# A change to a kernel

A Trainium2 kernel in raw Bass. Each change is traced through the code before it is run; then its result is given, and at the end why.

## The inputs

From the reference program:

~~~python
kernel_name = 'mk_gnn_ffn_d1_gnn_r16_9cabc9'
~~~

The reference program's inputs, by name, type and shape:

~~~text
x: float32 [625, 1024]
src: int32 [10625]
dst: int32 [10625]
L0_gnn_W_self0: float32 [1024, 1024]
L0_gnn_W_neigh0: float32 [1024, 1024]
L0_gnn_b0: float32 [1024]
L0_gnn_W_self1: float32 [1024, 1024]
L0_gnn_W_neigh1: float32 [1024, 1024]
L0_gnn_b1: float32 [1024]
L0_ffn_gate_w: float32 [8, 1024]
L0_ffn_experts_gate_up: float32 [8, 2816, 1024]
L0_ffn_experts_down: float32 [8, 1024, 1408]
L0_ffn_shared_gate_w: float32 [176, 1024]
L0_ffn_shared_up_w: float32 [176, 1024]
L0_ffn_shared_down_w: float32 [1024, 176]
L0_ffn_shared_expert_gate_w: float32 [1, 1024]
~~~

## The kernel

This version passes the check below. Parts that the changes do not touch are left out, as marked.

~~~python
import numpy as np
import concourse.bass as bass
from concourse import mybir
from contextlib import ExitStack, contextmanager
F32 = mybir.dt.float32
F32R = mybir.dt.float32r
F16 = mybir.dt.float16
I32 = mybir.dt.int32
ALU = mybir.AluOpType
ACT = mybir.ActivationFunctionType
AX = mybir.AxisListType
N = 625
TP = 125
NT = 5
D = 1024
KC = 8
NE = 8
NEDGE = 10625
EC = NEDGE // TP
GE = 5
NG = EC // GE
RING = 15
HW = 314
IC = 11
NB = 5
YROWS = 2 * N + NB * 128
UNIT = 2048
NRAW = 4
NHL = 2
SW = 362
EPS = 1e-5
class Counter:
    def __init__(self, sem, step=1):
        self.sem, self.step, self.n = sem, step, 0
    def now(self):
        return (self.sem, self.n)
class Engine:
    def __init__(self, sem, kind):
        self.main = Counter(sem)
        self.kind = kind
        self.ops = []
        self.top = self.ops
        self.seen = {}
        self.regs = None
    def wait(self, *tokens):
        for sem, n in tokens:
            if n > self.seen.get(id(sem), 0):
                self.seen[id(sem)] = n
                self.ops.append(lambda e, s=sem, v=n: e.wait_ge(s, v))
    def run(self, fn):
        self.ops.append(fn)
    def do(self, fn, counter=None):
        c = counter or self.main
        c.n += c.step
        self.ops.append(lambda e, s=c.sem, k=c.step: fn(e).then_inc(s, k))
        return (c.sem, c.n)
    def then(self, fn):
        self.wait(self.do(fn))
    @contextmanager
    def branch(self, cond):
        outer, seen = self.ops, dict(self.seen)
        self.ops = []
        yield
        outer.append((cond, self.ops))
        self.ops, self.seen = outer, seen
    @contextmanager
    def when(self, x, b):
        if b == 0:
            yield
        else:
            with self.branch(lambda: self.regs[x] > 128 * b):
                yield
    def replay(self, e):
        def go(ops):
            for op in ops:
                if isinstance(op, tuple):
                    cond, body = op
                    with e.If(cond()):
                        go(body)
                else:
                    op(e)
        go(self.top)
def build(nc, x, src, dst, b0, b1, wn0, ws0, wn1, ws1, sgu, sd, wgu, wd, out):
    ctx = ExitStack()
    with ctx:
        def sem(name):
            return ctx.enter_context(nc.semaphore(name))
        def sb(name, shape, dt):
            return ctx.enter_context(nc.sbuf_tensor(name, shape, dt))
# ... lines 90 to 94 left out
        ones = sb("ones", [128, 128], F32)
        before = sb("before", [128, NE, NE], F32)
        stm = sb("stm", [128, NE, NE], F32)
        start = sb("start", [128, NE], F32)
        starti = sb("starti", [128, NE], I32)
# ... lines 100 to 122 left out
        sc = sb("sc", [128, NT, NE], F32)
        eg = sb("eg", [128, NT], F32)
        sw = sb("sw", [128, NT], F32)
        cnt = sb("cnt", [128, NT, NE], F32)
        sel = sb("sel", [128, NT, NE], F32)
        sel16 = sb("sel16", [128, NT, NE], F16)
        wt = sb("wt", [128, NT, NE], F32)
        total = sb("total", [128, NE], F32)
        pos = sb("pos", [128, NT, NE], F32)
        posm = sb("posm", [128, NT, NE], F32)
# ... lines 133 to 143 left out
        ne = sb("ne", [128, NE], I32)
        idx = sb("idx", [128, NE * NB], I32)
        raw = [sb(f"raw{i}", [128, UNIT], F32) for i in range(NRAW)]
        wh = [sb(f"wh{i}", [128, UNIT], F32R) for i in range(NHL)]
        wl = [sb(f"wl{i}", [128, UNIT], F32R) for i in range(NHL)]
        base = (nc.sbuf_base + 31) // 32 * 32
        def at(name, shape, dt, offset):
            return nc.alloc_sbuf_tensor_at(name, shape, dt, offset=base + offset)
        R1, R2, RA, XR, RX = 0, 40960, 81920, 107520, 128000
        hTh = at("hTh", [128, KC, 640], F32R, R1)
        hTl = at("hTl", [128, KC, 640], F32R, R1 + 20480)
        z2h = at("z2h", [128, NT, D], F32R, R1)
        z2l = at("z2l", [128, NT, D], F32R, R1 + 20480)
        x1 = at("x1", [128, NT, D], F32, R2)
        h1 = at("h1", [128, NT, D], F32, R2 + 20480)
        zh = at("zh", [128, KC, NT, 128], F32R, R2)
        zl = at("zl", [128, KC, NT, 128], F32R, R2 + 20480)
        yTh = at("yTh", [128, KC, 640], F32R, R2)
        yTl = at("yTl", [128, KC, 640], F32R, R2 + 20480)
        x2Th = at("x2Th", [128, KC, 640], F32R, R2)
        x2Tl = at("x2Tl", [128, KC, 640], F32R, R2 + 20480)
        ath = at("ath", [128, NT, 640], F32R, RA)
        atl = at("atl", [128, NT, 640], F32R, RA + 12800)
        an = at("an", [128, NT, 640], F32, XR)
        srci = at("srci", [128, EC], I32, XR + 16384)
        dsti = at("dsti", [128, EC], I32, XR + 16736)
        xres = at("xres", [128, NT, D], F32, XR)
        onehot = [at("ohA", [128, 10, 2, 640], F16, RA), at("ohB", [128, 4, 2, 640], F16, XR + 4096),
                  at("ohC", [128, 1, 2, 640], F16, RX)]
        ohs = [t[:, i, 0, :] for t, n in zip(onehot, (10, 4, 1)) for i in range(n)]
        ohd = [t[:, i, 1, :] for t, n in zip(onehot, (10, 4, 1)) for i in range(n)]
        r32 = [at(f"r32{i}", [128, 640], F32, RX + 2560 * i) for i in range(2)]
        b1t = at("b1t", [1, D], F32, RX + 5120)
        x2 = [at(f"x2{i}", [128, D], F32, RX + 4096 * i) for i in range(2)]
        hsTh = at("hsTh", [128, 2, 640], F32R, RA)
        hsTl = at("hsTl", [128, 2, 640], F32R, RA + 5120)
        hs = at("hs", [128, NT, 176], F32, RA + 10240)
        sg = at("sg", [128, NT, 176], F32, R1 + 24576)
        Pm = at("Pm", [128, NT, 640], F16, R1 + 16384)
        gt = at("gt", [128, NT, NE, NE], F32, R1 + 35584)
        eq = at("eq", [128, NT, NE, NE], F32, R1 + 36864)
        XTh = at("XTh", [128, NB, KC, 128], F32R, R1)
        XTl = at("XTl", [128, NB, KC, 128], F32R, R1 + 20480)
        eTh = at("eTh", [128, NB, IC, 128], F32R, R2)
        eTl = at("eTl", [128, NB, IC, 128], F32R, R2 + 28160)
        Xg = [at(f"Xg{i}", [128, D], F32, 97280 + 4096 * i) for i in range(2)]
        yst = [at(f"yst{i}", [128, 512], F32, 107520 + 2048 * i) for i in range(3)]
        sl = [at(f"sl{i}", [128, 128], F32, 134144 + 512 * i) for i in range(NB)]
        he = [at(f"he{i}", [128, 128], F32, (105472 + 512 * i) if i < 4 else 136704) for i in range(NB)]
        Pl = at("Pl", [128, NT, 640], F16, 107520)
        gtl = at("gtl", [128, NT, NE, NE], F32, 107520)
        wh.append(at("wh2", [128, UNIT], F32R, 117760))
        wl.append(at("wl2", [128, UNIT], F32R, 125952))
        wh.append(at("wh3", [128, UNIT], F32R, R1))
        wl.append(at("wl3", [128, UNIT], F32R, R1 + 8192))
        acc = at("acc", [128, NT, D], F32, R1)
        ylo = at("ylo", [128, NT, D], F32, R1 + 20480)
        yhi = at("yhi", [128, NT, D], F32, R2)
        at("end", [128, 8], F32, RX + 9216)
        ps = ctx.enter_context(nc.psum_tensor("ps", [128, 4096], F32))
        def bank(k):
            return ps[:, 512 * k:512 * k + 512]
        x2d = nc.dram_tensor("x2d", [N, D], F32, kind="Internal").ap()
        yd = nc.dram_tensor("yd", [YROWS, D], F32, kind="Internal").ap()
        accd = nc.dram_tensor("accd", [N, D], F32, kind="Internal").ap()
        pe, act, dve, pool, sp = (Engine(sem(f"s_{n}"), k) for n, k in (
            ("pe", mybir.EngineType.PE), ("act", mybir.EngineType.Activation), ("dve", mybir.EngineType.DVE),
            ("pool", mybir.EngineType.Pool), ("sp", mybir.EngineType.SP)))
        def registers(eng, into, ap, top):
            eng.run(lambda e: into.extend(nc.values_load_multi_w_load_instructions(
                ap, engines=[eng.kind], min_val=0, max_val=top, bass_reorder=False)[1]))
        def dma_counter(name):
            return Counter(sem(name), 16)
        xt_ = "j p h -> p j h"
        x_t = x.rearrange("(j p) h -> p j h", p=TP)
        x2_t = x2d.rearrange("(j p) h -> p j h", p=TP)
        acc_t = accd.rearrange("(j p) h -> p j h", p=TP)
        out_t = out.rearrange("(j p) h -> p j h", p=TP)
        units = []
        for w in (wn0, ws0, wn1, ws1):
            for q in range(4):
                units.append((w[q // 2, q % 2] if len(w.shape) == 4 else w[q], 128, UNIT))
        units += [(sgu[0], 128, 4 * SW), (sgu[1], 128, 4 * SW), (sd, 128, UNIT)]
        U_SH = 16
        U_FF = 19
        for e in range(NE):
            units += [(wgu[e, c], 128, UNIT) for c in range(IC)]
            for half in range(2):
                units += [(wd[e, half, :, 2048 * d:min(2048 * d + 2048, 5632)], 128, min(2048, 5632 - 2048 * d))
# ... lines 233 to 237 left out
        def slot(u):
            if u == U_FF - 1:
                return 3
            return u % 2 if u < U_FF else (u - U_FF) % 3
        def lay_there(u):
            if u == U_FF - 1:
                return [last_z2[0]]
            if u == U_FF + 2:
                return [t_accd[0]]
            if u < U_FF + 2:
                last = u - 2 if u < U_FF else u - 3
            else:
                last = u - 3
            return [unit_done[last]] if last >= 0 else []
        def load(u):
            ap, p, n = units[u]
            if u >= NRAW:
                sp.wait(conv_hi[u - NRAW], conv_lo[u - NRAW])
            loaded[u] = sp.do(lambda e: e.dma_start(raw[u % NRAW][0:p, 0:n], ap), raw_dma[u % NRAW])
        def convert(u, rest=None):
            rest = rest or dve
            if u >= len(units):
                return
            assert u == next_conv[0]
            next_conv[0] += 1
            load_ahead(u)
            _, p, n = units[u]
            r, h, l = raw[u % NRAW], wh[slot(u)], wl[slot(u)]
            act.wait(loaded[u])
            act.wait(*lay_there(u))
            rest.wait(*lay_there(u))
            conv_hi[u] = act.do(lambda e: e.activation(h[0:p, 0:n], r[0:p, 0:n], ACT.Copy))
            rest.wait(loaded[u], conv_hi[u])
            conv_lo[u] = rest.do(lambda e: e.tensor_tensor(l[0:p, 0:n], r[0:p, 0:n], h[0:p, 0:n].bitcast(F32),
                                                          ALU.subtract))
        next_load = [0]
        def load_ahead(u):
            while next_load[0] <= min(u + NRAW - 1, len(units) - 1):
                if next_load[0] >= NRAW and next_load[0] - NRAW not in conv_lo:
                    break
                load(next_load[0])
                next_load[0] += 1
# ... lines 280 to 289 left out
        pool.do(lambda e: e.memset(zero16[:, :], 0.0))
        pool.do(lambda e: e.memset(before[:, :, :], 1.0))
        pool.do(lambda e: e.iota(tokid[:, :], [[TP, NT]], base=0, channel_multiplier=1,
                                 allow_small_or_imprecise_dtypes=True))
# ... lines 294 to 298 left out
        pool.do(lambda e: e.affine_select(out=tri[:, :], in_=tri[:, :], compare_op=ALU.is_gt, fill=0.0,
                                          base=0, pattern=[[1, 128]], channel_multiplier=-1))
        t_const = pool.do(lambda e: e.affine_select(out=before[:, :, :], in_=before[:, :, :], compare_op=ALU.is_gt,
                                                    fill=0.0, base=0, pattern=[[1, NE], [-1, NE]],
                                                    channel_multiplier=0))
        def layer_norm_stats(src_ap, j):
            for half in range(2):
                half_stats(src_ap, j, half)
            return layer_norm_deviation(j)
        def half_stats(src_ap, j, half):
            dve.do(lambda e: e.bn_stats(st[0:TP, j, half, :], src_ap[:, 512 * half:512 * half + 512]))
        def layer_norm_deviation(j):
            dve.wait(dve.main.now())
            dve.then(lambda e: e.bn_aggr(mv[0:TP, j, :], st[0:TP, j, :, :]))
            t = dve.do(lambda e: e.tensor_scalar(sd_[0:TP, j:j + 1], mv[0:TP, j, 1:2], EPS, None, ALU.add))
            act.wait(t)
            t = act.do(lambda e: e.activation(sd_[0:TP, j:j + 1], sd_[0:TP, j:j + 1], ACT.Sqrt))
            return t
        def layer_norm_apply(dst_ap, src_ap, j, t):
            dve.wait(t)
            dve.then(lambda e: e.reciprocal(rs[0:TP, j:j + 1], sd_[0:TP, j:j + 1]))
            return dve.do(lambda e: e.tensor_scalar(dst_ap, src_ap, mv[0:TP, j, 0:1], rs[0:TP, j:j + 1],
                                                    ALU.subtract, ALU.mult))
        free = {k: () for k in range(8)}
        def split_from_psum(hi_ap, lo_ap, p_ap, ready, banks):
            act.wait(ready)
            th = act.do(lambda e: e.activation(hi_ap, p_ap, ACT.Copy))
            dve.wait(ready, th)
            tl = dve.do(lambda e: e.tensor_tensor(lo_ap, p_ap, hi_ap.bitcast(F32), ALU.subtract))
            for k in banks:
                free[k] = (th, tl)
            return th, tl
        def turn(src_ap, j, hT, lT, banks=(6, 7)):
            for q, k in enumerate(banks):
                pe.wait(*free[k])
                pe.wait(t_const)
                def mm(e, q=q, k=k):
                    for i in range(4):
                        r = e.transpose(bank(k)[:, TP * i:TP * i + TP], src_ap[:, 128 * (4 * q + i):128 * (4 * q + i) + 128],
                                        ident[0:TP, 0:TP])
                    return r
# ... lines 340 to 370 left out
        def ends_to_tiles():
            def ends_of_groups(e):
                e.transpose(bank(5)[0:NG, 0:TP], first[0:TP, :], ident[0:TP, 0:TP])
                return e.transpose(bank(5)[0:NG, 128:128 + TP], last[0:TP, :], ident[0:TP, 0:TP])
            pe.wait(t_ends, *free[5])
            dve.wait(pe.do(ends_of_groups))
            dve.do(lambda e: e.tensor_reduce(ends[0:NG, 0:1], bank(5)[0:NG, 0:TP], AX.X, ALU.min))
            dve.then(lambda e: e.tensor_reduce(ends[0:NG, 1:2], bank(5)[0:NG, 128:128 + TP], AX.X, ALU.max))
            dve.then(lambda e: e.tensor_tensor(over[0:NG], ends[0:NG, :].unsqueeze(2).to_broadcast([NG, 2, 4]),
                                               thr[0:NG, :].unsqueeze(1).to_broadcast([NG, 2, 4]), ALU.is_ge))
            t_tiles.append(dve.do(lambda e: e.tensor_reduce(tiles[0:NG, :], over[0:NG], AX.X, ALU.add)))
        def tiles_to_row():
            def row_of_tiles(e):
                e.transpose(bank(5)[0:1, 256:256 + NG], tiles[0:NG, 0:1], ident[0:NG, 0:NG])
                return e.transpose(bank(5)[0:1, 256 + NG:256 + 2 * NG], tiles[0:NG, 1:2], ident[0:NG, 0:NG])
            pe.wait(*t_tiles)
            dve.wait(pe.do(row_of_tiles))
            t_win.append(dve.do(lambda e: e.tensor_copy(win[:, :], bank(5)[0:1, 256:256 + 2 * NG])))
            free[5] = tuple(t_win)
        oh_t, oh_read = {}, {}
        def one_hots(cs):
            for c in cs:
                if c >= RING:
                    dve.wait(oh_read[(c - RING) // GE])
                dve.do(lambda e, c=c: e.tensor_scalar(ohs[c % RING][0:TP, 0:626], iota[0:TP, 0:626],
                                                      srcf[0:TP, c:c + 1], None, ALU.is_equal))
                oh_t[c] = dve.do(lambda e, c=c: e.tensor_scalar(ohd[c % RING][0:TP, :], iota[0:TP, 0:640],
                                                                dstf[0:TP, c:c + 1], None, ALU.is_equal))
        def tokens_by_weights(u0, hT, lT, ready, evac, bias=None):
            pe.wait(*ready)
            for half in range(2):
                for kq in range(2):
                    u = u0 + 2 * half + kq
                    pe.wait(conv_hi[u], conv_lo[u])
                    for j in range(NT):
                        if kq == 0:
                            pe.wait(*free[j])
                        def mm(e, half=half, kq=kq, j=j, u=u):
                            if bias is not None and kq == 0:
# ... lines 410 to 430 left out
        def evac_z(half, j, t):
            z_t.extend(split_from_psum(zh[0:TP, 4 * half:4 * half + 4, j, :], zl[0:TP, 4 * half:4 * half + 4, j, :],
                                       bank(j)[0:TP, :].rearrange("p (a b) -> p a b", a=4), t, [j]))
# ... lines 434 to 442 left out
        for k in range(8):
            pe.wait(*free[k])
        def zero_banks(e):
            for k in range(7):
                r = e.matmul(bank(k), zero16[:, :], iota[:, 0:512], start=True, stop=False, skip_group_check=True)
            return r
        pe.do(zero_banks)
        def count(e, g, t):
            a0, a1 = 640 * t, 640 * t + 2 * HW
            for c in range(GE * g, GE * g + GE):
                a = a0
                while a < a1:
                    z = min(a1, (a // 512 + 1) * 512)
                    e.matmul(ps[:, a:z], ohd[c % RING][0:TP, 128 * t:128 * t + 128], ohs[c % RING][0:TP, a - a0:z - a0],
                             start=False, stop=False, skip_group_check=True)
                    a = z
# ... lines 459 to 466 left out
        def close_banks(e):
            for k in range(7):
                r = e.matmul(bank(k), zero16[:, :], iota[:, 0:512], start=False, stop=True, skip_group_check=True)
            return r
# ... lines 471 to 481 left out
        def own(o):
            u = 4 + o // 2
            ka = 2 * (o % 2)
            pe.wait(conv_hi[u], conv_lo[u], *free[ka], *free[ka + 1])
            def mm(e):
                for k in range(KC):
                    w0 = 1024 * (o % 2) + 128 * k
                    wv, wlv = (w[slot(u)][:, w0:w0 + 128] for w in (wh, wl))
                    for lhs, rhs in ((wv, hTh), (wv, hTl), (wlv, hTh)):
                        for q in range(2):
                            r = e.matmul(bank(ka + q)[:, 0:HW], lhs, rhs[:, k, HW * q:HW * q + HW],
                                         start=(k == 0 and lhs is wv and rhs is hTh), stop=False)
                return r
# ... lines 495 to 500 left out
            def mm(e):
                for s in range(NT):
                    a_, b_ = zh[0:TP, o, s, :], zl[0:TP, o, s, :]
                    for n, (lhs, rhs) in enumerate(((a_, ath), (a_, atl), (b_, ath))):
                        for q in range(2):
                            r = e.matmul(bank(ka + q)[:, 0:HW], lhs, rhs[0:TP, s, HW * q:HW * q + HW], start=False,
                                         stop=(s == NT - 1 and n == 2))
                return r
            t = pe.do(mm)
            p_ap = ps[:, 512 * ka:512 * ka + 1024].rearrange("p (q n) -> p q n", q=2)[:, :, 0:HW]
            def in_two(ap):
                return ap[:, 0:2 * HW].rearrange("p (q n) -> p q n", q=2)
# ... lines 513 to 523 left out
        for s, k in enumerate((4, 6, 2, 4, 6)):
            pe.wait(*free[k], *free[k + 1])
            def mm(e, s=s, k=k):
                for t in range(NT):
                    r = e.transpose(ps[0:TP, 512 * k + 128 * t:512 * k + 128 * t + 128], an[:, t, TP * s:TP * s + TP],
                                    ident[:, :])
                return r
# ... lines 531 to 544 left out
        def evac_z2(half, j, t):
            c = slice(512 * half, 512 * half + 512)
            z2_t.extend(split_from_psum(z2h[0:TP, j, c], z2l[0:TP, j, c], bank(j)[0:TP, :], t, [j]))
        tokens_by_weights(8, yTh, yTl, t_yT, evac_z2)
        res_t = {}
        def evac_self(half, j, t):
            c = slice(512 * half, 512 * half + 512)
            dve.wait(t, t_xr)
            t = dve.do(lambda e: e.tensor_tensor(xres[0:TP, j, c], bank(j)[0:TP, :], xres[0:TP, j, c], ALU.add))
            free[j] = (t,)
            res_t[half, j] = t
        pe.wait(t_b1)
# ... lines 557 to 560 left out
        def neighbours(j, half):
            k = half
            pe.wait(*free[k])
            c = slice(512 * half, 512 * half + 512)
            def mm(e):
                for s in range(NT):
                    a_, b_ = ath[0:TP, s, TP * j:TP * j + TP], atl[0:TP, s, TP * j:TP * j + TP]
                    for n, (lhs, rhs) in enumerate(((a_, z2h), (a_, z2l), (b_, z2h))):
                        r = e.matmul(bank(k)[0:TP, :], lhs, rhs[0:TP, s, c], start=(s == 0 and n == 0),
                                     stop=(s == NT - 1 and n == 2))
                return r
            t = pe.do(mm)
            dve.wait(t, res_t[half, j])
            t = dve.do(lambda e: e.tensor_tensor(xres[0:TP, j, c], bank(k)[0:TP, :], xres[0:TP, j, c], ALU.add))
            free[k] = (t,)
            dve.wait(t)
            half_stats(xres[0:TP, j, :], j, half)
        def norm_x2(j):
            t = layer_norm_deviation(j)
            if j >= 2:
                dve.wait(x2_sent[j - 2], x2_turned[j - 2])
            t = layer_norm_apply(x2[j % 2][0:TP, :], xres[0:TP, j, :], j, t)
            pool.wait(t)
            x2_sent[j] = pool.do(lambda e: e.dma_start(x2_t[:, j, :], x2[j % 2][0:TP, :]), s_x2[j % 2])
            return t
        def turn_x2(j, t):
            pe.wait(t)
            x2T_t[j] = turn(x2[j % 2][0:TP, :], j, x2Th, x2Tl)
            x2_turned[j] = pe.main.now()
        sh_t, lg_t, hs_t, hsT_t = {}, {}, {}, {}
        GB = (2, 3, 4, 5, 0)
        V = slice(0, TP)
        def shared_gate_up(j):
            k = GB[j]
            pe.wait(*x2T_t[j], *free[k])
            for u in (U_SH, U_SH + 1):
                pe.wait(conv_hi[u], conv_lo[u])
            def mm(e):
                o = bank(k)[V, 0:SW]
                for i in range(KC):
                    a_, b_ = (w[:, i, TP * j:TP * j + TP] for w in (x2Th, x2Tl))
                    s, c = slot(U_SH + i // 4), slice(SW * (i % 4), SW * (i % 4) + SW)
                    e.matmul(o, a_, wl[s][:, c], start=(i == 0), stop=False)
                    e.matmul(o, a_, wh[s][:, c], start=False, stop=False)
                    r = e.matmul(o, b_, wh[s][:, c], start=False, stop=(i == KC - 1))
                return r
            sh_t[j] = pe.do(mm)
            dve.wait(sh_t[j])
            lg_t[j] = dve.do(lambda e: e.tensor_copy(lg[V, j, :], bank(k)[V, 352:SW]))
        silu_t = {}
        def shared_silu(j):
            act.wait(lg_t[j])
            silu_t[j] = act.do(lambda e: e.activation(sg[V, j, :], bank(GB[j])[V, 0:176], ACT.Silu))
        def shared_product(j):
            k = GB[j]
            dve.wait(silu_t[j])
            hs_t[j] = dve.do(lambda e: e.tensor_tensor(hs[V, j, :], sg[V, j, :], bank(k)[V, 176:352], ALU.mult))
            free[k] = (hs_t[j],)
        def shared_turn(j, k):
            pe.wait(hs_t[j], *free[k])
            def mm(e):
                for c, n in ((0, 128), (1, 48)):
                    r = e.transpose(bank(k)[0:n, TP * c:TP * c + TP], hs[V, j, 128 * c:128 * c + n], ident[0:TP, 0:TP])
                return r
            t = pe.do(mm)
            act.wait(t)
            parts = [((slice(0, n), c, slice(TP * j, TP * j + TP)), bank(k)[0:n, TP * c:TP * c + TP])
                     for c, n in ((0, 128), (1, 48))]
            for o, p_ap in parts:
                th = act.do(lambda e, o=o, p_ap=p_ap: e.activation(hsTh[o], p_ap, ACT.Copy))
            dve.wait(t, th)
            for o, p_ap in parts:
                tl = dve.do(lambda e, o=o, p_ap=p_ap: e.tensor_tensor(hsTl[o], p_ap, hsTh[o].bitcast(F32),
                                                                      ALU.subtract))
            free[k] = (th, tl)
            hsT_t[j] = (th, tl)
        down_t = {}
        DOWN = ((1, 2), (3, 4), (5, 0), (1, 2), (3, 4))
        def shared_down(j):
            u = U_SH + 2
            pe.wait(conv_hi[u], conv_lo[u], *hsT_t[j])
            for half in range(2):
                k = DOWN[j][half]
                pe.wait(*free[k])
                def mm(e, half=half, k=k):
                    for c in range(2):
                        a_, b_ = (w[:, c, TP * j:TP * j + TP] for w in (hsTh, hsTl))
                        w0 = 1024 * c + 512 * half
                        wv, wlv = (w[slot(u)][:, w0:w0 + 512] for w in (wh, wl))
                        e.matmul(bank(k)[V, :], a_, wlv, start=(c == 0), stop=False)
                        e.matmul(bank(k)[V, :], a_, wv, start=False, stop=False)
                        r = e.matmul(bank(k)[V, :], b_, wv, start=False, stop=(c == 1))
                    return r
                down_t[j, half] = pe.do(mm)
        def shared_sum(j):
            for half in range(2):
                k = DOWN[j][half]
                c = slice(512 * half, 512 * half + 512)
                dve.wait(down_t[j, half])
                t = dve.do(lambda e, k=k, c=c: e.scalar_tensor_tensor(
                    out=xres[V, j, c], in0=bank(k)[V, :], scalar=sw[V, j:j + 1], in1=xres[V, j, c], op0=ALU.mult,
                    op1=ALU.add))
                free[k] = (t,)
            return t
        t_prev = None
        for j in range(NT):
            neighbours(j, 0)
            if j:
                turn_x2(j - 1, t_prev)
            neighbours(j, 1)
            t_prev = norm_x2(j)
            if j == NT - 1:
                last_z2.append(pe.main.now())
            if j:
                shared_gate_up(j - 1)
        pool.wait(last_z2[0])
        pool.do(lambda e: e.memset(hsTh[:, 1, :].bitcast(F32), 0.0))
        t_hs0 = pool.do(lambda e: e.memset(hsTl[:, 1, :].bitcast(F32), 0.0))
        act.wait(t_hs0)
        dve.wait(t_hs0)
        turn_x2(NT - 1, t_prev)
        convert(U_SH + 2)
        for j in range(NT - 1):
            shared_silu(j)
        for j in range(NT - 1):
            shared_product(j)
        shared_gate_up(NT - 1)
        unit_done[U_SH] = unit_done[U_SH + 1] = sh_t[NT - 1]
        dve.wait(lg_t[NT - 1])
        dve.then(lambda e: e.tensor_reduce(mx[V, :], lg[V, :, 0:NE], AX.X, ALU.max))
        dve.then(lambda e: e.tensor_tensor(lgm[V, :, :], lg[V, :, 0:NE], mx[V, :].unsqueeze(2).to_broadcast([TP, NT, NE]),
                                           ALU.subtract))
        act.wait(dve.main.now())
        t_ex = act.do(lambda e: e.activation(ex[V, :, :], lgm[V, :, :], ACT.Exp))
        t_eg = act.do(lambda e: e.activation(eg[V, :].unsqueeze(2), lg[V, :, 8:9], ACT.Exp, scale=-1.0))
        shared_silu(NT - 1)
        shared_turn(0, 6)
        shared_turn(1, 7)
        dve.wait(t_ex)
        dve.then(lambda e: e.tensor_reduce(sm[V, :], ex[V, :, :], AX.X, ALU.add))
        dve.then(lambda e: e.reciprocal(rsm[V, :], sm[V, :]))
        dve.then(lambda e: e.tensor_tensor(sc[V, :, :], ex[V, :, :], rsm[V, :].unsqueeze(2).to_broadcast([TP, NT, NE]),
                                           ALU.mult))
        S4 = [TP, NT, NE, NE]
        mine = sc[V, :, :].unsqueeze(3).to_broadcast(S4)
        other = sc[V, :, :].unsqueeze(2).to_broadcast(S4)
        below = before[V, :, :].unsqueeze(1).to_broadcast(S4)
        dve.do(lambda e: e.tensor_tensor(gt[V], other, mine, ALU.is_gt))
        dve.then(lambda e: e.tensor_tensor(eq[V], other, mine, ALU.is_equal))
        dve.then(lambda e: e.tensor_tensor(eq[V], eq[V], below, ALU.mult))
        dve.then(lambda e: e.tensor_tensor(gt[V], gt[V], eq[V], ALU.add))
        dve.then(lambda e: e.tensor_reduce(cnt[V], gt[V], AX.X, ALU.add))
        dve.do(lambda e: e.tensor_scalar(sel16[V], cnt[V], 1.5, None, ALU.is_lt))
        dve.then(lambda e: e.tensor_scalar(sel[V], cnt[V], 1.5, None, ALU.is_lt))
        t_sel = dve.main.now()
        shared_down(0)
        pe.wait(t_sel, *free[6])
        sel2d = sel16[V, :, :].rearrange("p j f -> p (j f)")
        def ranks(e):
            p, s = bank(6)[V, 0:40].rearrange("p (j f) -> p j f", j=NT), bank(6)[:, 64:72]
            e.matmul(bank(6)[V, 0:40], tri[V, 0:TP], sel2d, start=True, stop=False, skip_group_check=True)
            for j in range(NT - 1):
                e.matmul(p[:, j + 1:NT, :], ones16[V, 0:TP],
                         sel16[V, j, :].unsqueeze(1).to_broadcast([TP, NT - 1 - j, NE]), start=False,
                         stop=(j == NT - 2), skip_group_check=True)
            for j in range(NT):
                r = e.matmul(s, ones16[V, :], sel16[V, j, :], start=(j == 0), stop=(j == NT - 1), skip_group_check=True)
            return r
        t_rank = pe.do(ranks)
        shared_product(NT - 1)
        shared_turn(2, 7)
        shared_turn(3, 7)
        dve.wait(t_rank)
        ranked = bank(6)[V, 0:40].rearrange("p (j f) -> p j f", j=NT)
        dve.do(lambda e: e.scalar_tensor_tensor(out=posm[V], in0=ranked, scalar=1.0, in1=sel[V], op0=ALU.add,
                                                op1=ALU.mult))
        t_ne = dve.do(lambda e: e.tensor_copy(ne[:, :], bank(6)[:, 64:72]))
        dve.do(lambda e: e.tensor_copy(total[:, :], bank(6)[:, 64:72]))
        dve.then(lambda e: e.tensor_copy(pos[V], ranked))
        free[6] = (dve.main.now(),)
        mask_t, p_done, idx_t = {}, {}, {}
        def slot_mask(x_):
            P = Pl if x_ else Pm
            if x_ > 1:
                dve.wait(p_done[x_ - 1])
            for j in range(NT):
                mask_t[x_] = dve.do(lambda e, j=j: e.tensor_scalar(P[V, j, :], iota[V, 1:641], posm[V, j, x_:x_ + 1],
                                                                   None, ALU.is_equal))
        def slot_list(x_, k):
            P = Pl if x_ else Pm
            pe.wait(mask_t[x_], *free[k])
            def mm(e):
                for b in range(NB):
                    o = bank(k)[:, NB * x_ + b:NB * x_ + b + 1]
                    for j in range(NT):
                        r = e.matmul(o, P[V, j, 128 * b:128 * b + 128], tokid[V, j:j + 1], start=(j == 0),
                                     stop=(j == NT - 1))
                return r
            p_done[x_] = pe.do(mm)
            dve.wait(p_done[x_])
            c = slice(NB * x_, NB * x_ + NB)
            idx_t[x_] = dve.do(lambda e: e.tensor_copy(idx[:, c], bank(k)[:, c]))
            free[k] = (idx_t[x_],)
        def load_counts(eng):
            eng.wait(t_ne)
            eng.regs = []
            registers(eng, eng.regs, ne[0:1, :], N)
        slot_mask(0)
        shared_down(1)
        slot_list(0, 6)
        load_counts(pool)
        shared_down(2)
        shared_turn(4, 7)
        dve.wait(t_eg)
        dve.then(lambda e: e.tensor_scalar(eg[V, :], eg[V, :], 1.0, None, ALU.add))
        dve.then(lambda e: e.reciprocal(sw[V, :], eg[V, :]))
        shared_sum(0)
        shared_sum(1)
        shared_down(3)
        shared_sum(2)
        convert(U_FF)
        shared_down(4)
        load_counts(act)
        load_counts(pe)
        shared_sum(3)
        t_shared = shared_sum(4)
        load_counts(dve)
        dve.then(lambda e: e.tensor_tensor(stm[:, :, :], before[:, :, :],
                                           total[:, :].unsqueeze(1).to_broadcast([128, NE, NE]), ALU.mult))
        dve.do(lambda e: e.tensor_reduce(start[:, :], stm[:, :, :], AX.X, ALU.add))
        dve.wait(dve.main.now())
        t_start = dve.do(lambda e: e.tensor_copy(starti[:, :], start[:, :]))
        def places():
            dve.wait(p_done[1])
            dve.do(lambda e: e.tensor_tensor(wt[V], sc[V], sel[V], ALU.mult))
            dve.do(lambda e: e.tensor_tensor(rows[V], pos[V], start[V, :].unsqueeze(1).to_broadcast([TP, NT, NE]),
                                             ALU.add))
            dve.then(lambda e: e.tensor_tensor(gtl[V], sel[V, :, :].unsqueeze(2).to_broadcast(S4), below, ALU.mult))
            dve.then(lambda e: e.tensor_reduce(nlow[V], gtl[V], AX.X, ALU.add))
            dve.then(lambda e: e.scalar_tensor_tensor(out=hi_[V], in0=nlow[V], scalar=0.5, in1=sel[V], op0=ALU.is_gt,
                                                      op1=ALU.mult))
            dve.then(lambda e: e.tensor_tensor(lo_[V], sel[V], hi_[V], ALU.subtract))
            for n, (m, v) in enumerate(((lo_, wt), (hi_, wt), (lo_, rows), (hi_, rows))):
                dve.do(lambda e, n=n, m=m, v=v: e.tensor_tensor(pr[n][V], m[V], v[V], ALU.mult))
            dve.wait(dve.main.now())
            for n, r in enumerate((wlo, whi, rlo, rhi)):
                dve.then(lambda e, n=n, r=r: e.tensor_reduce(r[V, :], pr[n][V], AX.X, ALU.add))
            dve.do(lambda e: e.tensor_copy(ilo[V, :], rlo[V, :]))
            return dve.do(lambda e: e.tensor_copy(ihi[V, :], rhi[V, :]))
        first_row = []
        s_acc = dma_counter("s_acc")
        def counters(eng, name, step=1):
            return [eng.main if eng and b == 0 else Counter(sem(f"s_{name}{b}"), step) for b in range(NB)]
        c_pe, c_act, c_dve = counters(pe, "peb"), counters(act, "actb"), counters(dve, "dveb")
        x_pe, x_act, x_dve = counters(pe, "pex"), counters(act, "actx"), counters(dve, "dvex")
        gat = counters(None, "gat", 16)
        ywr = [counters(None, f"ywr{h}", 16) for h in range(2)]
        class Skips:
            def __init__(self, x_, eng, cs):
                self.n = [c.n for c in cs]
                self.cs = cs
                for b in range(1, NB):
                    eng.wait(cs[b].now())
                    eng.run(lambda e, b=b: self.emit(e, eng, x_, b))
            def end(self):
                self.total = [c.n - n for c, n in zip(self.cs, self.n)]
            def emit(self, e, eng, x_, b):
                with e.If(eng.regs[x_] < 128 * b + 1):
                    if self.cs[b].step == 16:
                        e.inc_swdge_sem([self.cs[b].sem], [self.total[b]], mode="add")
                    else:
                        e.sem_inc(self.cs[b].sem, self.total[b])
        gather_t, turned_t, XT_t = {}, {}, {}
        pool.wait(*[x2_sent[j] for j in range(NT)])
        uses = {6: {"idx": free[6]}, 7: {"idx": free[7]}}
        def bank_free(k):
            return [t for ts in uses[k].values() for t in ts]
        def first_gathers(x_):
            sk = Skips(x_, pool, gat)
            pool.wait(idx_t[x_])
            for b in range(2):
                gather(x_, b)
            return sk
        def gather(x_, b):
            with pool.when(x_, b):
                for key in [(x_, b - 2)] if b >= 2 else [(x_ - 1, i) for i in range(b, NB, 2)]:
                    if key in turned_t:
                        pool.wait(turned_t[key])
                gather_t[x_, b] = pool.do(lambda e: e.indirect_dma_start(
                    out=Xg[b % 2][:, :], out_offset=None, in_=x2d[:, :],
                    in_offset=bass.IndirectOffsetOnAxis(ap=idx[:, NB * x_ + b:NB * x_ + b + 1], axis=0)), gat[b])
        def turn_tokens(x_, b):
            with pe.when(x_, b), act.when(x_, b), dve.when(x_, b):
                pe.wait(gather_t[x_, b])
                for q in range(2):
                    k = 6 + q
                    pe.wait(*bank_free(k))
                    def mm(e, q=q, k=k):
                        for i in range(4):
                            r = e.transpose(bank(k)[:, 128 * i:128 * i + 128],
                                            Xg[b % 2][:, 128 * (4 * q + i):128 * (4 * q + i) + 128], ident[:, :])
                        return r
                    t = pe.do(mm, x_pe[b])
                    p_ap = bank(k).rearrange("p (a t) -> p a t", a=4)
                    ho, lo = XTh[:, b, 4 * q:4 * q + 4, :], XTl[:, b, 4 * q:4 * q + 4, :]
                    act.wait(t)
                    th = act.do(lambda e, ho=ho, p_ap=p_ap: e.activation(ho, p_ap, ACT.Copy), x_act[b])
                    dve.wait(t, th)
                    tl = dve.do(lambda e, ho=ho, lo=lo, p_ap=p_ap: e.tensor_tensor(lo, p_ap, ho.bitcast(F32),
                                                                                   ALU.subtract), x_dve[b])
                    XT_t[x_, b, q] = (th, tl)
                    uses[k]["x", b] = (th, tl)
                turned_t[x_, b] = t
            if b + 2 < NB:
                gather(x_, b + 2)
        def main_bank(b, half):
            return half if b == 0 else b + 1
        bfree = {(b, h): () for b in range(NB) for h in range(2)}
        y_t, y_sent, mul_t, gu_t, tT, eT_t, silu_t = {}, {}, {}, {}, {}, {}, {}
        yst_free = {i: () for i in range(3)}
        sk = [first_gathers(0), Skips(0, pe, x_pe), Skips(0, act, x_act), Skips(0, dve, x_dve)]
        for b in range(NB):
            turn_tokens(0, b)
        for s in sk:
            s.end()
        pool.wait(t_shared)
        t_accd.append(pool.do(lambda e: e.dma_start(acc_t, xres[V, :, :]), s_acc))
        pool.wait(t_start)
        registers(pool, first_row, starti[0:1, :], 2 * N)
        convert(U_FF + 1)
        for b in range(NB):
            for h in range(2):
                k = main_bank(b, h)
                bfree[b, h] = free[k]
        def rows_written():
            return [c.now() for cs in ywr for c in cs]
        def turn_h(x_, c, b):
            k = 6 + (b + c) % 2
            pe.wait(mul_t[x_, c, b], *bank_free(k))
            tT[c, b] = pe.do(lambda e: e.transpose(bank(k)[:, 0:128], he[b][:, :], ident[:, :]), c_pe[b])
        def keep_h(x_, c, b):
            k = 6 + (b + c) % 2
            act.wait(tT[c, b])
            th = act.do(lambda e: e.activation(eTh[:, b, c, :], bank(k)[:, 0:128], ACT.Copy), c_act[b])
            dve.wait(tT[c, b], th)
            tl = dve.do(lambda e: e.tensor_tensor(eTl[:, b, c, :], bank(k)[:, 0:128], eTh[:, b, c, :].bitcast(F32),
                                                  ALU.subtract), c_dve[b])
            uses[k]["h", b] = (th, tl)
            eT_t[x_, c, b] = (th, tl)
        for x_ in range(NE):
            sk = [Skips(x_, pe, c_pe), Skips(x_, act, c_act), Skips(x_, dve, c_dve), Skips(x_, pool, ywr[0]),
                  Skips(x_, pool, ywr[1])]
            u0 = U_FF + 17 * x_
            for c in range(IC):
                u = u0 + c
                pe.wait(conv_hi[u], conv_lo[u])
                if u > U_FF:
                    convert(u + 2)
                for b in range(NB - 1, -1, -1):
                    with pe.when(x_, b), act.when(x_, b), dve.when(x_, b):
                        par = c % 2
# ... lines 922 to 926 left out
                        def mm(e, b=b, k=k, u=u):
                            o = bank(k)[:, 0:256]
                            for i in range(KC):
                                wv, wlv = (w[slot(u)][:, 256 * i:256 * i + 256] for w in (wh, wl))
                                e.matmul(o, XTh[:, b, i, :], wlv, start=(i == 0), stop=False)
                                e.matmul(o, XTh[:, b, i, :], wv, start=False, stop=False)
                                r = e.matmul(o, XTl[:, b, i, :], wv, start=False, stop=(i == KC - 1))
                            return r
# ... lines 935 to 946 left out
                        mul_t[x_, c, b] = dve.do(lambda e, b=b, k=k: e.tensor_tensor(
                            he[b][:, :], sl[b][:, :], bank(k)[:, 128:256], ALU.mult), c_dve[b])
                        bfree[kb] = (mul_t[x_, c, b],)
                        if c:
                            keep_h(x_, c - 1, b)
                if u == U_FF:
                    convert(u + 2)
                if x_ + 1 < NE and c == 3:
                    dve.wait(*(rows_written() if x_ else t_accd))
                    slot_mask(x_ + 1)
                if x_ + 1 < NE and c == 5:
                    k = 6 + c % 2
                    free[k] = bank_free(k)
                    slot_list(x_ + 1, k)
                    uses[k]["idx"] = free[k]
                if x_ == 0 and c == 6:
                    t_rows = places()
                    act.wait(t_rows)
            if x_ + 1 < NE:
                next_sk = [first_gathers(x_ + 1), Skips(x_ + 1, pe, x_pe), Skips(x_ + 1, act, x_act),
                           Skips(x_ + 1, dve, x_dve)]
            else:
                t_gu_end = pe.main.now()
                pool.wait(t_gu_end, *t_accd, t_rows)
                t_acc = pool.do(lambda e: e.dma_start(acc[V, :, :], acc_t), dma_counter("s_acc2"))
                pool.wait(*rows_written())
                s_lo = dma_counter("s_lo")
                for j in range(NT):
                    t_lo = pool.do(lambda e, j=j: e.indirect_dma_start(
                        out=ylo[V, j, :], out_offset=None, in_=yd[0:2 * N, :],
                        in_offset=bass.IndirectOffsetOnAxis(ap=ilo[V, j:j + 1], axis=0)), s_lo)
            pool.wait(*rows_written(), t_zero)
            for half in range(2):
                for d in range(3):
                    u = u0 + IC + 3 * half + d
                    pe.wait(conv_hi[u], conv_lo[u])
                    convert(u + 2)
                    chunks = range(4 * d, min(4 * d + 4, IC))
                    for b in range(NB - 1, -1, -1):
                        k = main_bank(b, half)
                        kb = (b, half) if b == 0 else (b, 0)
                        with pe.when(x_, b), act.when(x_, b), pool.when(x_, b):
# ... lines 989 to 991 left out
                            def mm(e, b=b, k=k, u=u, d=d, chunks=chunks):
                                for i, c in enumerate(chunks):
                                    wv, wlv = (w[slot(u)][:, 512 * i:512 * i + 512] for w in (wh, wl))
                                    e.matmul(bank(k), eTh[:, b, c, :], wlv, start=(c == 0), stop=False)
                                    e.matmul(bank(k), eTh[:, b, c, :], wv, start=False, stop=False)
                                    r = e.matmul(bank(k), eTl[:, b, c, :], wv, start=False, stop=(c == IC - 1))
                                return r
# ... lines 999 to 1011 left out
                    if half == 0 and d == 0:
                        for b in range(NB - 1, -1, -1):
                            with pe.when(x_, b), act.when(x_, b), dve.when(x_, b):
                                turn_h(x_, IC - 1, b)
                                keep_h(x_, IC - 1, b)
                    if x_ + 1 < NE and 3 * half + d < NB:
                        turn_tokens(x_ + 1, 3 * half + d)
            if x_ + 1 < NE:
                for s in next_sk:
                    s.end()
            for s in sk:
                s.end()
        dve.wait(t_acc, t_lo)
        for j in range(NT):
            dve.then(lambda e, j=j: e.scalar_tensor_tensor(out=acc[V, j, :], in0=ylo[V, j, :], scalar=wlo[V, j:j + 1],
                                                           in1=acc[V, j, :], op0=ALU.mult, op1=ALU.add))
        pool.wait(*rows_written())
        pool.wait(pe.main.now())
        s_out = dma_counter("s_out")
        for j in range(NT):
# ... lines 1032 to 1048 left out
def kernel(x, src, dst, L0_gnn_W_self0, L0_gnn_W_neigh0, L0_gnn_b0, L0_gnn_W_self1, L0_gnn_W_neigh1, L0_gnn_b1,
# ... lines 1050 to 1053 left out
    A = np.ascontiguousarray
    def halves(w):
        return A(np.asarray(w).reshape(2, 4, 128, 2, 512).transpose(3, 0, 2, 1, 4)).reshape(2, 2, 128, 2048)
    def columns(w):
        return A(np.asarray(w).reshape(8, 128, 4, 2, 128).transpose(2, 1, 3, 0, 4)).reshape(4, 128, 2048)
# ... lines 1059 to 1081 left out
    aps = {n: nc.dram_tensor(n, a.shape, mybir.dt.from_np(a.dtype), kind="ExternalInput").ap()
           for n, a in arrays.items()}
    out = nc.dram_tensor("out", (N, D), F32, kind="ExternalOutput").ap()
# ... lines 1085 to 1088 left out
~~~

## The check

Each version is built for the chip and then run in the instruction-level simulator with its race detector on. The run must end, and the outputs must be finite and agree with the reference within bounds. A version can fail by a data race, a semaphore race, a deadlock, NaN or inf, wrong values, a read of memory that it has not written, or a refusal by the build. The simulator fills memory that was never written with NaN and refuses most reads of bytes that still belong to an earlier tile. The race detector takes semaphore waits and drains, with what follows from them, as order. Queue order serves between TensorE's matmuls and transposes, except in the row-tile case below; on another engine it does not order a compute instruction's write after an earlier compute instruction's read, whatever the distance. It also counts as data races, when nothing orders them, two engines on one PSUM bank and 32-partition quadrant, reads included; two matmuls from different row tiles of one tiling mode into one bank and quadrant; and two Pool instructions in which different Q7 cores both read or both write the same 16 partitions, the cores being counted from each operand's start partition. A wait on an engine's compute instruction covers its earlier compute instructions. Most reads of SBUF or PSUM bytes last written under another tensor's name are refused, padding included.

## Change 1, to the kernel above

~~~diff
--- before.py
+++ after.py
@@ -671,14 +671,15 @@
             t_prev = norm_x2(j)
             if j == NT - 1:
                 last_z2.append(pe.main.now())
-            if j:
-                shared_gate_up(j - 1)
+            if j >= 2:
+                shared_gate_up(j - 2)
         pool.wait(last_z2[0])
         pool.do(lambda e: e.memset(hsTh[:, 1, :].bitcast(F32), 0.0))
         t_hs0 = pool.do(lambda e: e.memset(hsTl[:, 1, :].bitcast(F32), 0.0))
         act.wait(t_hs0)
         dve.wait(t_hs0)
         turn_x2(NT - 1, t_prev)
+        shared_gate_up(NT - 2)
         convert(U_SH + 2)
         for j in range(NT - 1):
             shared_silu(j)
@@ -690,12 +691,13 @@
         dve.then(lambda e: e.tensor_reduce(mx[V, :], lg[V, :, 0:NE], AX.X, ALU.max))
         dve.then(lambda e: e.tensor_tensor(lgm[V, :, :], lg[V, :, 0:NE], mx[V, :].unsqueeze(2).to_broadcast([TP, NT, NE]),
                                            ALU.subtract))
-        act.wait(dve.main.now())
+        t_lgm = dve.main.now()
+        shared_turn(0, 6)
+        shared_turn(1, 7)
+        act.wait(t_lgm)
         t_ex = act.do(lambda e: e.activation(ex[V, :, :], lgm[V, :, :], ACT.Exp))
         t_eg = act.do(lambda e: e.activation(eg[V, :].unsqueeze(2), lg[V, :, 8:9], ACT.Exp, scale=-1.0))
         shared_silu(NT - 1)
-        shared_turn(0, 6)
-        shared_turn(1, 7)
         dve.wait(t_ex)
         dve.then(lambda e: e.tensor_reduce(sm[V, :], ex[V, :, :], AX.X, ALU.add))
         dve.then(lambda e: e.reciprocal(rsm[V, :], sm[V, :]))
@@ -714,6 +716,7 @@
         dve.then(lambda e: e.tensor_scalar(sel[V], cnt[V], 1.5, None, ALU.is_lt))
         t_sel = dve.main.now()
         shared_down(0)
+        shared_down(1)
         pe.wait(t_sel, *free[6])
         sel2d = sel16[V, :, :].rearrange("p j f -> p (j f)")
         def ranks(e):
@@ -727,9 +730,12 @@
                 r = e.matmul(s, ones16[V, :], sel16[V, j, :], start=(j == 0), stop=(j == NT - 1), skip_group_check=True)
             return r
         t_rank = pe.do(ranks)
+        dve.wait(t_eg)
+        dve.then(lambda e: e.tensor_scalar(eg[V, :], eg[V, :], 1.0, None, ALU.add))
+        dve.do(lambda e: e.reciprocal(sw[V, :], eg[V, :]))
+        t_sw = dve.main.now()
         shared_product(NT - 1)
         shared_turn(2, 7)
-        shared_turn(3, 7)
         dve.wait(t_rank)
         ranked = bank(6)[V, 0:40].rearrange("p (j f) -> p j f", j=NT)
         dve.do(lambda e: e.scalar_tensor_tensor(out=posm[V], in0=ranked, scalar=1.0, in1=sel[V], op0=ALU.add,
@@ -766,30 +772,8 @@
             eng.regs = []
             registers(eng, eng.regs, ne[0:1, :], N)
         slot_mask(0)
-        shared_down(1)
         slot_list(0, 6)
         load_counts(pool)
-        shared_down(2)
-        shared_turn(4, 7)
-        dve.wait(t_eg)
-        dve.then(lambda e: e.tensor_scalar(eg[V, :], eg[V, :], 1.0, None, ALU.add))
-        dve.then(lambda e: e.reciprocal(sw[V, :], eg[V, :]))
-        shared_sum(0)
-        shared_sum(1)
-        shared_down(3)
-        shared_sum(2)
-        convert(U_FF)
-        shared_down(4)
-        load_counts(act)
-        load_counts(pe)
-        shared_sum(3)
-        t_shared = shared_sum(4)
-        load_counts(dve)
-        dve.then(lambda e: e.tensor_tensor(stm[:, :, :], before[:, :, :],
-                                           total[:, :].unsqueeze(1).to_broadcast([128, NE, NE]), ALU.mult))
-        dve.do(lambda e: e.tensor_reduce(start[:, :], stm[:, :, :], AX.X, ALU.add))
-        dve.wait(dve.main.now())
-        t_start = dve.do(lambda e: e.tensor_copy(starti[:, :], start[:, :]))
         def places():
             dve.wait(p_done[1])
             dve.do(lambda e: e.tensor_tensor(wt[V], sc[V], sel[V], ALU.mult))
@@ -878,11 +862,33 @@
         bfree = {(b, h): () for b in range(NB) for h in range(2)}
         y_t, y_sent, mul_t, gu_t, tT, eT_t, silu_t = {}, {}, {}, {}, {}, {}, {}
         yst_free = {i: () for i in range(3)}
-        sk = [first_gathers(0), Skips(0, pe, x_pe), Skips(0, act, x_act), Skips(0, dve, x_dve)]
-        for b in range(NB):
+        sk = [first_gathers(0)]
+        shared_down(2)
+        shared_turn(3, 7)
+        shared_turn(4, 6)
+        uses[6]["hs"], uses[7]["hs"] = free[6], free[7]
+        dve.wait(t_sw)
+        shared_sum(0)
+        shared_sum(1)
+        turn_tokens(0, 0)
+        for eng in (pe, act):
+            load_counts(eng)
+        shared_down(3)
+        convert(U_FF)
+        load_counts(dve)
+        shared_sum(2)
+        shared_down(4)
+        sk += [Skips(0, pe, x_pe), Skips(0, act, x_act), Skips(0, dve, x_dve)]
+        shared_sum(3)
+        for b in range(1, NB):
             turn_tokens(0, b)
         for s in sk:
             s.end()
+        t_shared = shared_sum(4)
+        dve.then(lambda e: e.tensor_tensor(stm[:, :, :], before[:, :, :],
+                                           total[:, :].unsqueeze(1).to_broadcast([128, NE, NE]), ALU.mult))
+        dve.then(lambda e: e.tensor_reduce(start[:, :], stm[:, :, :], AX.X, ALU.add))
+        t_start = dve.do(lambda e: e.tensor_copy(starti[:, :], start[:, :]))
         pool.wait(t_shared)
         t_accd.append(pool.do(lambda e: e.dma_start(acc_t, xres[V, :, :]), s_acc))
         pool.wait(t_start)
~~~

### Trace

1. The diff, hunk by hunk.
- Hunk 1: `shared_gate_up` lags two trips (j=0..2 in the loop); j=3 follows `turn_x2(NT - 1, ...)`. Banks `GB` = 2,3,4,5,0; weight slots 0,1.
- Hunk 2: `shared_turn(0, 6)` and `(1, 7)` move before the two Exp activations; new token `t_lgm`.
- Hunk 3: `shared_down(1)` (banks 3,4) moves before `ranks`.
- Hunk 4: the `eg`/`sw` lines move up; new token `t_sw`; `shared_turn(3, 7)` leaves.
- Hunk 5: the block from `shared_down(1)` to `t_start` is removed.
- Hunk 6: that block returns after `first_gathers(0)`, interleaved with `turn_tokens(0, b)`. `shared_turn(4)` uses bank 6; `uses[6]["hs"]` and `uses[7]["hs"]` are new. Touches `XTh`, `XTl`, `wh3`, `wl3`, `Xg`, counters `x_pe`, `x_act`, `x_dve`.

2. Hunk 1. Trip j=2 calls `shared_gate_up(0)`, and trip 4 calls `shared_gate_up(2)`, whose `x2T_t[2]` was set at trip 3. `shared_gate_up(3)` has `x2T_t[3]` from trip 4. The banks 2..5 are guarded by `pe.wait(*x2T_t[j], *free[k])`, and `neighbours` uses only banks 0 and 1. `last_z2` is still taken after the last `neighbours`. All `lg_t[0..3]` exist before the `shared_silu` loop. The body of `turn` is partly left out. Closed.

3. Hunk 2. `lgm` is written with `dve.then`, and `act.wait(t_lgm)` stands before the Exp. The same wait covers the `lg` copies that `t_eg` reads. `shared_turn(0, 6)` waits `hs_t[0]` and `free[6]`. Bank 0 is read by ScalarE in `shared_silu(4)` after `act.wait(lg_t[j])`. Nothing is open here.

4. Hunk 3. `shared_down(1)` needs `hsT_t[1]`, set in hunk 2. `free[3]` and `free[4]` are `hs_t[1]` and `hs_t[2]` from `shared_product`. Both banks are then held until `shared_sum(1)`, and the next writer, `shared_down(4)`, is traced after it and waits on its tokens.

5. Hunk 4. Is `sw` read stale? `dve.wait(t_eg)` precedes the add, `dve.then` orders the add before the reciprocal, and `dve.wait(t_sw)` precedes `shared_sum(0)`. That wait closes it.

6. Waits that leave with hunk 5: `dve.wait(t_eg)` is now in hunk 4. The `dve.wait(dve.main.now())` before `t_start` becomes `dve.then` on the reduce. `total` was covered by the `dve.then` copy into `pos`. The `t_ne` waits inside `load_counts` return in hunk 6. None is lost.

7. Banks 6 and 7 in hunk 6. `uses` captures `free[6] = idx_t[0]` and `free[7]` from `shared_turn(2, 7)`. `shared_turn(3, 7)` and `shared_turn(4, 6)` wait on those same tokens. The line `uses[6]["hs"], uses[7]["hs"] = free[6], free[7]` puts their readers into `bank_free`, which `turn_tokens` waits on. `shared_down(2)` takes banks 5 and 0, freed by products 3 and 4. `shared_down(3)` takes banks 1 and 2, after `shared_sum(0)`. The banks are in order.

8. `Skips` and registers. `turn_tokens(0, 0)` now precedes the three `Skips`. For b=0, `when` opens no branch and the counter is `eng.main`. `emit` uses only `total[1..4]`, so the counts are unchanged. `load_counts` for pe, act and dve all precede their `Skips`. The `gather(0, 2)` inside uses `pool.regs`, which were loaded earlier. No semaphore count disagrees.

9. What lies under `XTh`? Offsets from R1 = 0:
- `XTh[:, b]` is 8×128×4 = 4096 bytes, so b=0 is 0..4096, with q=0 at 0..2048 and q=1 at 2048..4096.
- `wh3` is `at("wh3", [128, UNIT], F32R, R1)`, bytes 0..8192. `wl3` is 8192..16384.
- `slot(u)` returns 3 for `U_FF - 1` = 18, and `shared_down` uses `u = U_SH + 2` = 18.
- `shared_down` reads `w0 = 1024 * c + 512 * half`. For c=0, half 0 is columns 0..511, bytes 0..2048, and half 1 is bytes 2048..4096.

So `XTh[:, 0]` is exactly the c=0 part of the shared down weights in `wh3`.

10. Order of these accesses. In the passing code every `shared_down` is on TensorE before the first `turn_tokens`, and `act.wait(t)` on the transposes covers them. In the new order `turn_tokens(0, 0)` comes after `shared_down(2)` but before `shared_down(3)` and `(4)`. ScalarE runs `e.activation(ho, p_ap, ACT.Copy)` into bytes 0..2048 after waiting only for `t`, the q=0 transposes. That covers downs 0..2 and not the later two.

11. Does TensorE wait for that write? Its waits after the q=0 transposes are these:
- `bank_free(7)`: tokens from `shared_turn(2)` and `(3)`.
- `t_ne`.
- In `shared_down(3)`: `conv_hi[18]`, `conv_lo[18]`, `hsT_t[3]`, and `free[1]`, `free[2]` from `shared_sum(0)`.
- In `shared_down(4)`: `hsT_t[4]`, and `free[3]`, `free[4]` from `shared_sum(1)`.

Every one was issued before `turn_tokens(0, 0)`, so none follows from its `th`. ScalarE in turn waits on nothing from `down_t[3, *]` before writing. The Trainium skill, "Trainium Architecture — The Big Picture", states that engines run in parallel and are ordered only through semaphores. The ScalarE write of `XTh[:, 0, 0:4, :]` and the TensorE read `e.matmul(bank(k)[V, :], a_, wv, ...)` of `wh3[:, 0:512]` touch the same bytes with no order either way. The q=1 write and half 1 repeat this.

12. What each schedule gives. If the matmul runs first, the later write is unordered against the read. If the copy runs first, the matmul reads `wh3` bytes last written as `XTh`. That read is unordered and also under another name, and the values would be token data in place of weights for tiles 3 and 4. TensorE has four more transposes, a register load and the `wlv` matmul in between, so the second schedule is quite possible.

13. Remaining overlaps.
- `XTl[:, 0]` is 20480..24576, over `Pm` (16384..22784). The reader `slot_list(0, 6)` is earlier on TensorE, and `dve.wait(t, th)` covers it. `sg` starts at 24576, just beyond.
- `XTh[:, 1..3]` cover 4096..16384, the rest of `wh3` and `wl3`, but `turn_tokens(0, 1..4)` follow `shared_down(4)` and ScalarE waits on their transposes.
- `Xg` (97280..105472) clears `hs`, which ends at 95680.
- `convert(U_FF)` writes slot 0 after `unit_done[16]`.
- `t_shared` is set before `pool.wait(t_shared)`, and `bfree` reads `free` after `shared_sum(4)`.

No further fault appears in these.

14. Weighing. Steps 2 to 8 and 13 close, there is no new allocation, and no operand changes engine or memory, so the build should succeed. The first fault met is the overlap of `XTh[:, 0]` with `wh3` in steps 9 to 12. The missing order between the ScalarE write and the `shared_down(3)` read holds on every schedule. The refusal for a read under another name needs the write to land first, so it ranks second, though close, and wrong values rank third. The forecast is a failure by data race between that ScalarE copy and the TensorE read of `wh3`.

Verdict before the run: it fails with a data race (chance of passing: 2 in 100).

### Result

The version read memory that it had not written, or went out of bounds.

~~~text
RuntimeError: Attempt to read data for sbuf tensor wh3_105 (id: 129) accessed memory that's potentially conflicting with
  - XTh_82 (line 151, 
~~~

## Trying a fix

Steps 9 to 12 found it: the refused `wh3` read is that of `shared_down(3)` or `(4)`, over bytes written as `XTh` in `turn_tokens(0, 0)`. The message is cut after line 151. TensorE must finish both downs before the transposes on which that copy waits.

~~~diff
--- before.py
+++ after.py
@@ -871,5 +871,4 @@
         shared_sum(0)
         shared_sum(1)
-        turn_tokens(0, 0)
         for eng in (pe, act):
             load_counts(eng)
@@ -879,4 +878,5 @@
         shared_sum(2)
         shared_down(4)
+        turn_tokens(0, 0)
         sk += [Skips(0, pe, x_pe), Skips(0, act, x_act), Skips(0, dve, x_dve)]
         shared_sum(3)
~~~

Every read of `wh3` now precedes the token transposes on TensorE, and `act.wait(t)` carries that order to the `XTh` write. Block 0 uses the main counters, so the `Skips` totals stay the same. The early gathers, banks 6 and 7 and `free` keep their waits, and no wait cycle appears: `shared_down(4)` needs only `shared_sum(1)` and `hsT_t[4]`. The remaining risk is a second fault in the reordered block or in left-out lines. Chance of passing: 88 in 100.

The patched version passed the check.

The pass confirms the move: all `wh3` reads now precede the transposes that the `XTh` copy waits on (not run on a chip). It cures the fault, but gives up turning tile 0 before `shared_down(3)` and `shared_down(4)`; keeping the transposes early and delaying only the copies could retain part of that (not tried). Beside the two tokens that the try names, `shared_down(4)` also names `conv_hi[18]` and `conv_lo[18]`; TensorE has already waited for both since `shared_down(0)`, so they add no new wait.

## Why change 1 failed

The deciding rule is the check's own: most reads of SBUF or PSUM bytes last written under another tensor's name are refused, and the matmul's read of `wh3` was one of them. In the original kernel every `shared_down` preceded the token transposes on TensorE, so `act.wait(t)` protected the same overlap.

The code settles that a chip would be harmed (not run): whenever the copy lands first, token data replaces weights for the reads that follow it.

The trace in hindsight. Steps 9 to 11 found the right bytes and instructions; their arithmetic holds. The error is the ranking in step 14: "The refusal for a read under another name needs the write to land first, so it ranks second". Step 12 called that order only "quite possible".

The printed code showed how early the write can land. The `q=0` copy waits only for four transposes. The bytes it overwrites are read by four later matmuls, two in half 0 of each of `shared_down(3)` and `shared_down(4)`; the `q=1` copy does the same to half 1. The first of these reads stands behind four more transposes, `load_counts(pe)` and the `wlv` matmul. With the write landing first, both rules apply at the same read, and the message shows that the name refusal was raised.

To carry over. When a reordering moves the first write of a tensor placed with `at` ahead of the last reads of another tensor on the same bytes, list the byte ranges and check that those reads are ordered before the write, directly or through other waits. If the write is traced first and has few waits left, the refused read under another name can be reported instead of the race.
